# A change to a kernel

A Trainium2 kernel in raw Bass. Each change is traced through the code before it is run; then its result is given, and at the end why.

## The inputs

The reference program's inputs, by name, type and shape:

~~~text
x: float32 [4096, 512]
adj: int32 [4096, 4096]
L0_gnn_Wq: float32 [512, 512]
L0_gnn_bq: float32 [512]
L0_gnn_Wk: float32 [512, 512]
L0_gnn_bk: float32 [512]
L0_gnn_Wv: float32 [512, 512]
L0_gnn_bv: float32 [512]
L0_gnn_Wo: float32 [512, 512]
L0_gnn_bo: float32 [512]
L0_gnn_W1: float32 [2048, 512]
L0_gnn_b1: float32 [2048]
L0_gnn_W2: float32 [512, 2048]
L0_gnn_b2: float32 [512]
L0_gnn_ln1_g: float32 [512]
L0_gnn_ln1_b: float32 [512]
L0_gnn_ln2_g: float32 [512]
L0_gnn_ln2_b: float32 [512]
~~~

## The kernel

This version passes the check below. Parts that the changes do not touch are left out, as marked.

~~~python
import numpy as np
import concourse.bass as bass
from concourse import mybir
from contextlib import ExitStack
F32 = mybir.dt.float32
BF16 = mybir.dt.bfloat16
F16 = mybir.dt.float16
I32 = mybir.dt.int32
U32 = mybir.dt.uint32
ALU = mybir.AluOpType
ACT = mybir.ActivationFunctionType
AX = mybir.AxisListType
P = 128
N = 4096
D = 512
H = 8
DK = D // H
F = 2048
EPS = 1e-5
SCALE = DK ** -0.5
CD = D // P
CF = F // P
T = N // P
# ... lines 24 to 34 stand in the diff
LO = 64
HI = N // LO
REC_K, REC_ADJ, REC_REL, REC = 0, CK, 2 * CK, 3 * CK
REC_TILE = N // CK
def wait_alone(engine, passed, *waits):
# ... lines 40 to 46 stand in the diff
        ps = lambda name, shape: ctx.enter_context(nc.psum_tensor(f"qkv_{name}", shape, F32))
        w = [sb(f"w_{n}", [P, CD, D]) for n in "qkv"]
        bq = sb("bq", [P, CD])
        x = [sb(f"x_{b}", [P, CD, G]) for b in range(2)]
        q = [sb(f"q_{b}", [P, TG, CD, P]) for b in range(2)]
        kv = [sb(f"kv_{b}", [P, TG, 2, D]) for b in range(2)]
# ... lines 53 to 56 left out
        iota = sb("iota", [P, P])
        column = sb("column", [P, 1])
        iota_item = sb("iota_item", [P, IMAX])
# ... lines 60 to 67 left out
        before = sb("before", [P, TG])
# ... lines 69 to 72 left out
        hi = sb("hi", [P, T * B])
        lo = sb("lo", [P, T * B])
        oh_hi = [sb(f"oh_hi_{b}", [P, B, HI], F16) for b in range(2)]
        oh_lo = [sb(f"oh_lo_{b}", [P, B, LO], F16) for b in range(2)]
        oh_n = [sb(f"oh_n_{b}", [P, B, LO], F16) for b in range(2)]
        node = sb("node", [HI, T, LO])
        TQ = T // 4
# ... lines 80 to 88 stand in the diff
        cum = sb("cum", [P, T])
        rnd = sb("rnd", [P, IMAX // NB])
        q_ps = ps("q_ps", [P, 2, G])
        kv_ps = ps("kv_ps", [P, 4, D])
        l_ps = ps("l_ps", [P, 2, 512])
        BASE = 256
# ... lines 95 to 108 left out
        chain = sem("chain")
        placed = sem("placed")
        rec_done, rec_out = sem("rec_done"), sem("rec_out")
        passed = sem("passed")
        block = ctx.enter_context(nc.Block())
        @block.sync
        def _(sp):
            def load(t, half, n):
                src = a["adj_tab"][bass.ds(t * N, N), :].rearrange("(p b) q -> p b q", b=B)
                sp.dma_start(adj[:, n, :, :], src[:, half * HALF:(half + 1) * HALF, :]).then_inc(adj_in[n], 16)
            for n, name in enumerate(("wqT", "wkT", "wvT")):
                sp.dma_start(w[n][:, :, :], a[name].rearrange("(c p) o -> p c o", p=P)).then_inc(w_in, 16)
            sp.dma_start(bq[:, :], a["bq"]).then_inc(w_in, 16)
            for n in range(4):
                load(n // 2, n % 2, n)
            with sp.Fori(1, T // 2) as pair:
                for n in range(4):
                    wait_alone(sp, passed, (red_done, pair * 4 + n - 3))
                    load(pair * 2 + n // 2, n % 2, n)
            for n in range(4):
                sp.wait_ge(rec_done, n + 1)
                sp.dma_start(rec_tab[0:T * REC_TILE, :].rearrange("(t h r) w -> h t (r w)", h=HI, r=LO // CK)[:, n * TQ:(n + 1) * TQ, :],
                             rec[:, :, :, :].rearrange("h t r w -> h t (r w)")).then_inc(rec_out, 16)
            sp.wait_ge(rec_done, 5)
            sp.dma_start(rec_tab[T * REC_TILE:T * REC_TILE + P, :], pad[:, :]).then_inc(rec_out, 16)
            sp.wait_ge(rec_out, 16 * 5)
            for b in range(2):
                sp.wait_ge(q_out[b], 16 * NG // 2)
                sp.wait_ge(kv_out[b], 16 * NG // 2)
        @block.gpsimd
        def _(pool):
# ... lines 140 to 142 left out
            def store(g, b):
                wait_alone(pool, passed, (q_done, (g + 1) * CD))
                pool.dma_start(q_tab[bass.ds(g * G, G), :].rearrange("(t p) f -> p t f", p=P),
                               q[b][:, :, :, :].rearrange("p t c q -> p t (c q)")).then_inc(q_out[b], 16)
                wait_alone(pool, passed, (kv_done, (g + 1) * 2 * TG))
                pool.dma_start(kv_tab[bass.ds(g * G, G), :].rearrange("(t p) f -> p t f", p=P),
                               kv[b][:, :, :, :].rearrange("p t c q -> p t (c q)")).then_inc(kv_out[b], 16)
            def numbers(batch):
                for i in range(TG):
                    wait_alone(pool, passed, (lo_done, batch * TG + i + 1))
# ... lines 153 to 176 left out
        def _(pe):
            pe.wait_ge(w_in, 16 * 4)
            def lists(batch, i):
# ... lines 180 to 184 left out
                for n in range(B):
                    mm = pe.matmul(l_ps[0:HI, b, 0:LO], oh_hi[b][:, n, :], oh_n[b][:, n, :], start=n == 0, stop=n == B - 1)
                mm.then_inc(list_sum, 1)
            def group(g, b):
                first = isinstance(g, int) and g == 0
                pe.wait_ge(x_in[b], g * 8 + 16 - 8 * b)
                for c in range(CD):
                    if not (first and c < 2):
                        pe.wait_ge(q_done, g * CD + c - 1)
                    for i in range(CD):
                        mm = pe.matmul(q_ps[:, c % 2, :], w[0][:, i, c * P:(c + 1) * P], x[b][:, i, :],
                                       start=i == 0, stop=i == CD - 1)
                    mm.then_inc(q_sum, 1)
                for t in range(TG):
                    for n in range(2):
# ... lines 200 to 202 left out
                        for i in range(CD):
                            mm = pe.matmul(kv_ps[:, at % 4, :], x[b][:, i, t * P:(t + 1) * P], w[1 + n][:, i, :],
# ... lines 205 to 253 left out
        def _(dve):
            at = 0
            def link(ins):
                nonlocal at
                at = at + 1
                ins.then_inc(chain, 1)
                dve.wait_ge(chain, at)
# ... lines 261 to 266 left out
            def flags(t, n, seen):
                dve.wait_ge(adj_in[n], seen * 16 + 16)
                dve.tensor_reduce(red[:, n, :], adj[:, n, :, :], AX.X, ALU.max, apply_absolute_value=True).then_inc(red_done, 1)
# ... lines 270 to 272 left out
            def one_hot(batch, i):
# ... lines 274 to 276 left out
                wide = lambda ap: ap[:, bass.ds(t * B, B)].unsqueeze(2).broadcast_to([P, B, LO])
                counted = iota[:, 0:LO].unsqueeze(1).broadcast_to([P, B, LO])
                dve.tensor_tensor(oh_lo[b][:, :, :], wide(lo), counted, ALU.is_equal).then_inc(lo_done, 1)
                dve.tensor_tensor(oh_hi[b][:, :, :], wide(hi), counted, ALU.is_equal).then_inc(hi_done, 1)
            def places(n):
# ... lines 282 to 286 left out
                dve.tensor_reduce(cnt[:, :], marks, AX.X, ALU.add).then_inc(cnt_done, 1)
# ... lines 288 to 296 left out
                dve.tensor_copy(hi[:, bass.ds(n * (TG * B), TG * B)], flat(part_i)).then_inc(chain, 1)
                link(dve.tensor_scalar(place_i[:, :, :], place_i[:, :, :], LO - 1, None, op0=ALU.bitwise_and))
                dve.wait_ge(chain, at + 1)
                dve.tensor_copy(lo[:, bass.ds(n * (TG * B), TG * B)], flat(place_i)).then_inc(placed, 1)
# ... lines 301 to 312 left out
            with dve.Fori(2, NG) as n:
                batch(n)
            at = batch_from + NG * LINKS
            for i in range(TG):
                one_hot(NG - 1, i)
            link(dve.tensor_scalar(gi[:, :], total[:, :], float(KEYS - 1), None, op0=ALU.add))
# ... lines 319 to 327 stand in the diff
            link(dve.tensor_scalar(it_t0, it_nth, float(P), None, op0=ALU.mult))
            link(dve.scalar_tensor_tensor(it_t0, it_tile, float(REC_TILE), it_t0, op0=ALU.mult, op1=ALU.add))
# ... lines 330 to 337 stand in the diff
            link(dve.tensor_scalar(rounds[:, 1:2], gf[:, 0:1], -1.0, None, op0=ALU.add))
            link(dve.memset(pad[:, REC_K:REC_ADJ], 0))
            link(dve.memset(pad[:, REC_ADJ:REC_REL], T * N))
            link(dve.memset(pad[:, REC_REL:REC].bitcast(F32), -1.0))
            for n in range(4):
                last = (n + 1) * TQ
# ... lines 344 to 350 left out
                link(dve.tensor_tensor(r0, slot[:, :].unsqueeze(1).broadcast_to([HI, TQ, LO]), col(total[0:HI, n * TQ:last]), ALU.is_lt))
                link(dve.scalar_tensor_tensor(nd, nd, float(N // 2 + 1), r0, op0=ALU.add, op1=ALU.mult))
                link(dve.tensor_scalar(part(REC_K), r4(nd), -1.0, 0.0, op0=ALU.add, op1=ALU.max))
                link(dve.tensor_scalar(r0, nd, 0.0, None, op0=ALU.is_equal))
                link(dve.tensor_tensor(r0, r0, col(tile_c[:, 1, n * TQ:last]), ALU.mult))
                link(dve.tensor_tensor(r1, nd, col(tile_c[:, 0, n * TQ:last]), ALU.add))
                link(dve.tensor_tensor(part(REC_ADJ), r4(r0), r4(r1), ALU.add))
# ... lines 358 to 364 stand in the diff
        ps = lambda name, shape: ctx.enter_context(nc.psum_tensor(f"att_{name}", shape, F32))
        sem = lambda name: ctx.enter_context(nc.semaphore(f"att_{name}"))
        sems = lambda name: [sem(f"{name}_{b}") for b in range(NB)]
        ident = sb("ident", [P, P])
        iota = sb("iota", [P, P])
        bk = sb("bk", [P, CD])
        index = ring("index", [P, 2], I32)
        index_out = ring("index_out", [P, 1], I32)
        rec = ring("rec", [P, REC], I32)
        kv = ring("kv", [P, CK, 2 * D])
        adj = ring("adj", [P, CK, P], I32)
        qT = ring("qT", [P, CD, P])
        maskT = ring("maskT", [P, CK, P])
# ... lines 378 to 398 stand in the diff
        index_done = sem("index_done")
        out_index = sem("out_index")
        ctx_stored = sem("ctx_stored")
        maskT_done = sem("maskT_done")
        tr_done = sem("tr_done")
        tr_read = sem("tr_read")
        s_done = sem("s_done")
        s_read = sem("s_read")
        stat_done = sem("stat_done")
        alpha_done = sem("alpha_done")
        p_done = sem("p_done")
        pT_done = sem("pT_done")
# ... lines 411 to 423 stand in the diff
                self.i = self.k * NB + self.b
                self.first = isinstance(self.k, int) and self.k == 0
                self.uses = self.k * 16 + 16
            def ahead(self, n):
                return Item(self.k, self.b + n)
        def each_step(engine, step, count):
# ... lines 430 to 435 left out
        def _(sp):
            sp.dma_start(ident[:, :], ident_in).then_inc(const_in, 16)
            sp.dma_start(iota[:, :], iota_in).then_inc(const_in, 16)
            sp.dma_start(bk[:, :], b_k).then_inc(const_in, 16)
        @block.gpsimd
        def _(pool):
            count = pool.value_load(rounds[0:1, 0:1], min_val=2, max_val=ROUNDS)
            last = pool.value_load(rounds[0:1, 1:2], min_val=1, max_val=ROUNDS - 1)
            def gather(out, src, index):
                return pool.indirect_dma_start(out=out, out_offset=None, in_=src,
                                               in_offset=bass.IndirectOffsetOnAxis(ap=index.bitcast(U32), axis=0))
            def load_rec(it):
                if not it.first:
                    wait_alone(pool, passed,
# ... lines 450 to 454 left out
                wait_alone(pool, passed, (index_done, it.i + 1))
                gather(rec[it.b][:, :], rec_tab, index[it.b][:, 0:1]).then_inc(rec_in[it.b], 16)
            def load_adj(it):
                wait_alone(pool, passed, (rec_in[it.b], it.uses))
                for c in range(CK):
# ... lines 460 to 485 stand in the diff
            load(Item(0, 1))
# ... lines 487 to 493 stand in the diff
                    wait_alone(pool, passed, (kv_in[b], (count + 1) * (16 * CK)), (q_in[b], count * 16 + 16))
        @block.tensor
        def _(pe):
            pe.wait_ge(const_in, 48)
            count = pe.value_load(rounds[0:1, 0:1], min_val=2, max_val=ROUNDS)
            def unless_first(it, before, value, semaphore):
                if not (it.first and it.b == 0 and before < 2):
                    pe.wait_ge(semaphore, value)
            def tr(it, n):
                if n == 0:
                    pe.wait_ge(maskT_done, it.i + 1)
                if n == 1:
                    pe.wait_ge(kv_in[it.b], it.uses * CK)
                if n == 0 and not (it.first and it.b == 0):
# ... lines 508 to 555 stand in the diff
            act.wait_ge(const_in, 48)
            count = act.value_load(rounds[0:1, 0:1], min_val=2, max_val=ROUNDS)
# ... lines 558 to 614 stand in the diff
                dve.wait_ge(chain, at)
            def masks(it, at):
                dve.wait_ge(rec_in[it.b], it.uses)
                dve.wait_ge(adj_in[it.b], it.uses * CK)
                if not it.first:
                    dve.wait_ge(tr_done, (it.i - NB) * TR + 1)
                for c in range(CK):
                    dve.scalar_tensor_tensor(maskT[it.b][:, c, :], iota[:, :], rec[it.b][:, REC_REL + c:REC_REL + c + 1].bitcast(F32),
                                             adj[it.b][:, c, :], op0=ALU.is_equal, op1=ALU.add).then_inc(chain, 1)
# ... lines 624 to 682 stand in the diff
def feed_forward(nc, x_rows, ctx_rows, woT, w1T, w2T, b_v, b_o, b_1, b_2, g_1, be_1, g_2, be_2, ident_in, out):
    with ExitStack() as ctx:
        sb = lambda name, shape, dt=F32: ctx.enter_context(nc.sbuf_tensor(f"ff_{name}", shape, dt))
        sem = lambda name: ctx.enter_context(nc.semaphore(f"ff_{name}"))
        ident = sb("ident", [P, P])
        wo = sb("wo", [P, CD, D])
        w1 = sb("w1", [P, CD, F])
        w2 = sb("w2", [P, CF, D])
        b1 = sb("b1", [P, CF])
# ... lines 692 to 698 stand in the diff
        h1T = sb("h1T", [P, CD, G])
        hid = sb("hid", [P, CF, G])
        ob = sb("ob", [P, TG, D])
        bn = sb("bn", [P, TG, 6])
        mv = sb("mv", [P, TG, 2])
# ... lines 704 to 709 left out
        tr_ps = ctx.enter_context(nc.psum_tensor("ff_tr_ps", [P, 2, G], F32))
        row_ps = ctx.enter_context(nc.psum_tensor("ff_row_ps", [P, 4, D], F32))
        hid_ps = ctx.enter_context(nc.psum_tensor("ff_hid_ps", [P, 2, G], F32))
        w_in = sem("w_in")
        cx_in = [sem(f"cx_in_{b}") for b in range(2)]
        x_in = sem("x_in")
        tr_done, tr_read = sem("tr_done"), sem("tr_read")
        row_done, row_read = sem("row_done"), sem("row_read")
        hid_done, hid_read = sem("hid_done"), sem("hid_read")
# ... lines 719 to 724 stand in the diff
        block = ctx.enter_context(nc.Block())
        first = lambda g: isinstance(g, int) and g == 0
        @block.sync
        def _(sp):
            sp.dma_start(ident[:, :], ident_in).then_inc(w_in, 16)
            sp.dma_start(wo[:, :, :], woT.rearrange("(c p) o -> p c o", p=P)).then_inc(w_in, 16)
            for n, v in enumerate((b_o, g_1, be_1, b_2, g_2, be_2)):
                sp.dma_start(vec[:, n, :], v.rearrange("(a o) -> a o", a=1).broadcast_to([P, D])).then_inc(w_in, 16)
            sp.dma_start(b1[:, :], b_1).then_inc(w_in, 16)
            sp.dma_start(bv[:, :], b_v).then_inc(w_in, 16)
# ... lines 735 to 742 stand in the diff
                sp.dma_start(xr[:, :, :], rows(x_rows, g)).then_inc(x_in, 16)
            def store(g):
                wait_alone(sp, passed, (ob_done, (g + 1) * TG))
                sp.dma_start(rows(out, g), ob[:, :, :]).then_inc(stored, 16)
            load(0, 0)
            load_x(0)
            sp.dma_start(w1[:, :, :], w1T.rearrange("(c p) o -> p c o", p=P)).then_inc(w_in, 16)
            sp.dma_start(w2[:, :, :], w2T.rearrange("(c p) o -> p c o", p=P)).then_inc(w_in, 16)
# ... lines 751 to 760 left out
            sp.wait_ge(stored, 16 * NG)
# ... lines 762 to 768 left out
        def _(pe):
            pe.wait_ge(w_in, 16 * 12)
            def tr(at, src, c):
                if not (isinstance(at, int) and at < 2):
                    pe.wait_ge(tr_read, at - 1)
                for t in range(TG):
# ... lines 775 to 783 stand in the diff
                        pe.wait_ge(row_read, row_at(g, 0, t) - 1)
                    for i in range(CD):
                        mm = pe.matmul(row_ps[:, t % 2, :], cxT[:, i, t * P:(t + 1) * P], wo[:, i, :],
                                       start=i == 0, stop=i == CD - 1)
                    mm.then_inc(row_done, 1)
            def hidden(g, b):
# ... lines 790 to 793 left out
                pe.wait_ge(tr_read, (g + 1) * 2 * CD)
                for f in range(CF):
                    pe.wait_ge(hid_read, g * CF + f + 1)
                    for i in range(CD):
                        mm = pe.matmul(hid_ps[:, f % 2, :], w1[:, i, f * P:(f + 1) * P], h1T[:, i, :],
                                       start=i == 0, stop=i == CD - 1)
                    mm.then_inc(hid_done, 1)
            def out_rows(g):
                pe.wait_ge(hid_read, (g + 1) * CF + 2)
                for t in range(TG):
                    pe.wait_ge(row_read, row_at(g, 1, t) - 1)
                    for i in range(CF):
                        mm = pe.matmul(row_ps[:, 2 + t % 2, :], hid[:, i, t * P:(t + 1) * P], w2[:, i, :],
                                       start=i == 0, stop=i == CF - 1)
                    mm.then_inc(row_done, 1)
# ... lines 809 to 821 left out
        def _(act):
# ... lines 823 to 825 left out
            def tr(g, kind, out):
                for c in range(CD):
                    act.wait_ge(tr_done, g * 2 * CD + kind * CD + c + 1)
                    bias = bv[:, c:c + 1] if kind == 0 else zero[:, :]
                    act.activation(out[:, c, :], tr_ps[:, c % 2, :], ACT.Identity, bias=bias).then_inc(tr_read, 1)
            def root(g, kind, t):
                mean_var, rstd = ((mv, rs), (mv2, rs2))[kind]
                act.wait_ge(var_done, row_at(g, kind, t) + 1)
                act.activation(rstd[:, t, :], mean_var[:, t, 1:2], ACT.Sqrt, bias=eps[:, :]).then_inc(root_done, 1)
# ... lines 835 to 845 left out
            def hidden(g):
# ... lines 847 to 852 left out
                for f in range(CF):
                    act.wait_ge(hid_done, g * CF + f + 1)
                    act.activation(hid[:, f, :], hid_ps[:, f % 2, :], ACT.Relu, bias=b1[:, f:f + 1]).then_inc(hid_read, 1)
# ... lines 856 to 867 left out
        def _(dve):
# ... lines 869 to 871 left out
            def norm(at, rows, out, stat, mean_var, rstd, gain, shift, sem_done, root_at):
                def link(ins):
                    nonlocal at
                    at = at + 1
                    ins.then_inc(chain, 1)
                    dve.wait_ge(chain, at)
                at = at + 1
                dve.bn_stats(stat, rows).then_inc(chain, 1)
                wait_alone(dve, passed, (chain, at))
                dve.bn_aggr(mean_var, stat).then_inc(var_done, 1)
                dve.wait_ge(root_done, root_at)
                link(dve.reciprocal(rstd, rstd))
                link(dve.tensor_scalar(rows, rows, mean_var[:, 0:1], rstd, op0=ALU.subtract, op1=ALU.mult))
                link(dve.tensor_tensor(rows, rows, vec[:, gain, :], ALU.mult))
                dve.tensor_tensor(out, rows, vec[:, shift, :], ALU.add).then_inc(sem_done, 1)
            CH1 = 6
            def chain_at(g, kind, t):
# ... lines 889 to 894 stand in the diff
                    dve.tensor_tensor(xr[:, t, :], xr[:, t, :], vec[:, BO, :], ALU.add).then_inc(chain, 1)
                    dve.wait_ge(chain, at + 1)
                    dve.wait_ge(row_done, row_at(g, 0, t) + 1)
                    dve.tensor_tensor(xr[:, t, :], xr[:, t, :], row_ps[:, t % 2, :], ALU.add).then_inc(row_read, 1)
                    dve.wait_ge(row_read, row_at(g, 0, t) + 1)
                    if t == 0 and not (isinstance(g, int) and g < 2):
                        dve.wait_ge(tr_done, (g - 1) * 2 * CD)
                    norm(at + 1, xr[:, t, :], h1[b][:, t, :], bn[:, t, :], mv[:, t, :], rs[:, t, :], G1, BE1, h1_done, row_at(g, 0, t) + 1)
                    dve.wait_ge(h1_done, g * TG + t + 1)
                    dve.sem_inc(chain, 1)
            def out_rows(g, b):
                for t in range(TG):
                    at = chain_at(g, 1, t)
                    dve.tensor_tensor(h1[b][:, t, :], h1[b][:, t, :], vec[:, B2, :], ALU.add).then_inc(chain, 1)
                    dve.wait_ge(chain, at + 1)
                    dve.wait_ge(row_done, row_at(g, 1, t) + 1)
                    dve.tensor_tensor(h1[b][:, t, :], h1[b][:, t, :], row_ps[:, 2 + t % 2, :], ALU.add).then_inc(row_read, 1)
# ... lines 912 to 915 left out
                    dve.sem_inc(chain, 1)
# ... lines 917 to 922 left out
            attn_rows(NG - 1, 1)
            out_rows(NG - 2, 0)
            out_rows(NG - 1, 1)
def layer(nc, a):
    dram = lambda name, shape, dt=F32: nc.dram_tensor(name, shape, dt, kind="Internal").ap()
# ... lines 928 to 939 stand in the diff
    p = np.arange(P)
    t = np.arange(T)
    own = p[:, None] * B // P == t[None, :]
    return {
        "ident": np.eye(P, dtype=np.float32),
        "iota": np.tile(np.arange(P, dtype=np.float32), (P, 1)),
        "iota_item": np.tile(np.arange(IMAX, dtype=np.float32), (P, 1)),
# ... lines 947 to 976 left out
~~~

## The check

Each version is built for the chip and then run in the instruction-level simulator with its race detector on. The run must end, and the outputs must be finite and agree with the reference within bounds. A version can fail by a data race, a semaphore race, a deadlock, NaN or inf, wrong values, a read of memory that it has not written, or a refusal by the build. The simulator fills memory that was never written with NaN and refuses most reads of bytes that still belong to an earlier tile. The race detector takes semaphore waits and drains, with what follows from them, as order. Queue order serves between TensorE's matmuls and transposes, except in the row-tile case below; on another engine it does not order a compute instruction's write after an earlier compute instruction's read, whatever the distance. It also counts as data races, when nothing orders them, two engines on one PSUM bank and 32-partition quadrant, reads included; two matmuls from different row tiles of one tiling mode into one bank and quadrant; and two Pool instructions in which different Q7 cores both read or both write the same 16 partitions, the cores being counted from each operand's start partition. A wait on an engine's compute instruction covers its earlier compute instructions. Most reads of SBUF or PSUM bytes last written under another tensor's name are refused, padding included.

## Change 1, to the kernel above

~~~diff
--- before.py
+++ after.py
@@ -24,11 +24,14 @@
 G = 512
 NG = N // G
 TG = G // P
-CK = 4
+CK = 2
 KEYS = CK * P
 MASKED = -8e9
 RESET = 1e30
-NB = 3
+BANK = 512
+HB = BANK // KEYS
+U = H // HB
+NB = 4
 ROUNDS = (T * (N // KEYS) + NB - 1) // NB
 IMAX = (ROUNDS + 2) * NB
 B = N // P
@@ -40,7 +43,7 @@
     for semaphore, value in waits:
         engine.wait_ge(semaphore, value)
         engine.sem_inc(passed, 1)
-def project_and_list(nc, a, q_tab, kv_tab, rec_tab, it_index, it_merge, rounds):
+def project_and_list(nc, a, q_tab, kv_tab, rec_tab, it_index, it_reset, rounds):
     with ExitStack() as ctx:
         sb = lambda name, shape, dt=F32: ctx.enter_context(nc.sbuf_tensor(f"qkv_{name}", shape, dt))
         sem = lambda name: ctx.enter_context(nc.semaphore(f"qkv_{name}"))
@@ -80,9 +83,10 @@
         rec = sb("rec", [HI, TQ, LO // CK, REC], I32)
         r0, r1 = (found[0:HI, n * TQ * LO:(n + 1) * TQ * LO].rearrange("h (t l) -> h t l", l=LO) for n in range(2))
         adj_flat = adj[:, :, :, :].rearrange("p n b q -> p (n b q)")
-        past = adj_flat.bitcast(BF16)[:, 0:IMAX * T].rearrange("p (i t) -> p i t", t=T)
+        IH = IMAX // 2
+        past = adj_flat.bitcast(BF16)[:, 0:IH * T].rearrange("p (i t) -> p i t", t=T)
         it_tile, it_same, it_nth, it_t0, it_t1 = (
-            adj_flat.bitcast(F32)[:, IMAX * T // 2 + n * IMAX:IMAX * T // 2 + (n + 1) * IMAX] for n in range(5))
+            adj_flat.bitcast(F32)[:, IH * T // 2 + n * IMAX:IH * T // 2 + (n + 1) * IMAX] for n in range(5))
         pad = sb("pad", [P, REC], I32)
         gi = sb("gi", [P, T], I32)
         gf = sb("gf", [P, T])
@@ -319,9 +323,10 @@
             link(dve.tensor_scalar(gi[:, :], gi[:, :], KEYS.bit_length() - 1, None, op0=ALU.arith_shift_right))
             link(dve.tensor_copy(gf[:, :], gi[:, :]))
             link(dve.tensor_tensor_scan(cum[:, :], ones[:, 0:T], gf[:, :], 0.0, op0=ALU.mult, op1=ALU.add))
-            link(dve.tensor_tensor(past, cum[:, :].unsqueeze(1).broadcast_to([P, IMAX, T]),
-                                   iota_item[:, :].unsqueeze(2).broadcast_to([P, IMAX, T]), ALU.is_le))
-            link(dve.tensor_reduce(it_tile, past, AX.X, ALU.add))
+            for n in range(2):
+                link(dve.tensor_tensor(past, cum[:, :].unsqueeze(1).broadcast_to([P, IH, T]),
+                                       iota_item[:, n * IH:(n + 1) * IH].unsqueeze(2).broadcast_to([P, IH, T]), ALU.is_le))
+                link(dve.tensor_reduce(it_tile[:, n * IH:(n + 1) * IH], past, AX.X, ALU.add))
             link(dve.memset(it_same, 0.0))
             link(dve.tensor_tensor(it_same[:, 1:IMAX], it_tile[:, 1:IMAX], it_tile[:, 0:IMAX - 1], ALU.is_equal))
             link(dve.tensor_tensor_scan(it_nth, ones[:, 0:IMAX], it_same, 0.0, op0=ALU.add, op1=ALU.mult))
@@ -330,8 +335,8 @@
             link(dve.tensor_scalar(it_index[:, 0, :], it_t0, float(T * REC_TILE), column[:, 0:1], op0=ALU.min, op1=ALU.add))
             link(dve.tensor_scalar(it_t1, it_tile, float(T - 1), float(P), op0=ALU.min, op1=ALU.mult))
             link(dve.tensor_scalar(it_index[:, 1, :], it_t1, column[:, 0:1], None, op0=ALU.add))
-            link(dve.scalar_tensor_tensor(it_merge[:, 0, :], it_tile, T - 0.5, it_same, op0=ALU.is_gt, op1=ALU.max))
-            link(dve.tensor_scalar(it_merge[:, 1, :], it_merge[:, 0, :], -1.0, RESET, op0=ALU.add, op1=ALU.mult))
+            link(dve.scalar_tensor_tensor(it_t0, it_tile, T - 0.5, it_same, op0=ALU.is_gt, op1=ALU.max))
+            link(dve.tensor_scalar(it_reset[:, :], it_t0, -1.0, RESET, op0=ALU.add, op1=ALU.mult))
             link(dve.tensor_scalar(rnd[:, :], iota_item[:, 0:IMAX:NB], cum[:, T - 1:T], None, op0=ALU.is_lt))
             link(dve.tensor_reduce(gf[:, 0:1], rnd[:, :], AX.X, ALU.add))
             link(dve.tensor_copy(rounds[:, 0:1], gf[:, 0:1]))
@@ -358,7 +363,7 @@
                 link(dve.tensor_tensor(part(REC_REL).bitcast(F32), r4(nd), r4(col(tile_c[:, 2, n * TQ:last])), ALU.add))
                 dve.sem_inc(rec_done, 1)
             dve.sem_inc(rec_done, 1)
-def attend(nc, adj_tab, q_tab, kv_tab, rec_tab, it_index, it_merge, rounds, b_k, ctx_out, ident_in, iota_in):
+def attend(nc, adj_tab, q_tab, kv_tab, rec_tab, it_index, it_reset, rounds, b_k, ctx_out, ident_in, iota_in):
     with ExitStack() as ctx:
         sb = lambda name, shape, dt=F32: ctx.enter_context(nc.sbuf_tensor(f"att_{name}", shape, dt))
         ring = lambda name, shape, dt=F32: [sb(f"{name}_{b}", shape, dt) for b in range(NB)]
@@ -378,21 +383,17 @@
         mask = ring("mask", [P, KEYS])
         kT = ring("kT", [P, CD, KEYS])
         s = ring("s", [P, H, KEYS])
-        pT = sb("pT", [P, 2, CK, P])
+        pT = sb("pT", [P, 2, HB * CK, P])
         gmax = ring("gmax", [P, H])
-        mold = sb("mold", [P, H])
-        mrun = sb("mrun", [P, H])
+        mrun = ring("mrun", [P, H])
         mdiff = ring("mdiff", [P, H])
         negm = ring("negm", [P, H])
         alpha = ring("alpha", [P, H])
         gsum = ring("gsum", [P, H])
-        lrun = sb("lrun", [P, H])
-        rinv = sb("rinv", [P, H])
-        orun = sb("orun", [P, H, DK])
-        cout = ring("cout", [P, D])
-        tr_ps = ps("tr_ps", [P, 2, KEYS])
-        s_ps = ps("s_ps", [P, 2, KEYS])
-        pT_ps = ps("pT_ps", [P, 2, KEYS])
+        orun = ring("orun", [P, H, DK + 1])
+        tr_ps = ps("tr_ps", [P, 2, BANK])
+        s_ps = ps("s_ps", [P, 2, BANK])
+        pT_ps = ps("pT_ps", [P, 2, BANK])
         o_ps = ps("o_ps", [P, 2, D])
         const_in = sem("const_in")
         rec_in, kv_in, adj_in, q_in = sems("rec_in"), sems("kv_in"), sems("adj_in"), sems("q_in")
@@ -411,13 +412,12 @@
         pT_read = sem("pT_read")
         pv_done = sem("pv_done")
         o_done = sem("o_done")
-        c_done = sem("c_done")
         init = sem("init")
         chain = sem("chain")
         passed = sem("passed")
         block = ctx.enter_context(nc.Block())
-        HH = H // 2
-        TR = 1 + CD
+        HH, UH = H // 2, U // 2
+        TR = 1 + CD // HB
         class Item:
             def __init__(self, k, b):
                 self.k, self.b = k + b // NB, b % NB
@@ -460,26 +460,26 @@
                     gather(adj[it.b][:, c, :], adj_tab, rec[it.b][:, REC_ADJ + c:REC_ADJ + c + 1]).then_inc(adj_in[it.b], 16)
             def load(it):
                 if not it.first:
-                    wait_alone(pool, passed, (s_done, (it.i - NB + 1) * H))
+                    wait_alone(pool, passed, (s_done, (it.i - NB + 1) * U))
                 gather(qT[it.b][:, :, :].rearrange("p c q -> p (c q)"), q_tab, index[it.b][:, 1:2]).then_inc(q_in[it.b], 16)
                 if not it.first:
-                    wait_alone(pool, passed, (pv_done, (it.i - NB + 1) * H))
+                    wait_alone(pool, passed, (pv_done, (it.i - NB + 1) * U))
                 for c in range(CK):
                     gather(kv[it.b][:, c, :], kv_tab, rec[it.b][:, REC_K + c:REC_K + c + 1]).then_inc(kv_in[it.b], 16)
             def store(it):
                 if not (it.first and it.b == 0):
                     wait_alone(pool, passed, (ctx_stored, it.i * 16))
                 pool.tensor_copy(index_out[it.b][:, :], it_index[:, 1, bass.ds(it.i, 1)]).then_inc(out_index, 1)
-                wait_alone(pool, passed, (out_index, it.i + 1), (c_done, it.i * 2 + 2))
+                wait_alone(pool, passed, (out_index, it.i + 1), (o_done, it.i + 1))
                 pool.indirect_dma_start(out=ctx_out, out_offset=bass.IndirectOffsetOnAxis(ap=index_out[it.b][:, :].bitcast(U32), axis=0),
-                                        in_=cout[it.b][:, :], in_offset=None).then_inc(ctx_stored, 16)
+                                        in_=orun[it.b][:, :, :].rearrange("p h d -> p (h d)"), in_offset=None).then_inc(ctx_stored, 16)
             def step(it):
                 load_rec(it.ahead(3))
                 load(it.ahead(2))
                 load_adj(it.ahead(3))
                 if not (it.first and it.b == 0):
                     store(Item(it.k - 1 if it.b == 0 else it.k, NB - 1 if it.b == 0 else it.b - 1))
-            for b in range(NB):
+            for b in range(3):
                 load_rec(Item(0, b))
                 load_adj(Item(0, b))
             load(Item(0, 0))
@@ -487,7 +487,7 @@
             each_step(pool, step, count)
             store(Item(last, NB - 1))
             wait_alone(pool, passed, (ctx_stored, count * (16 * NB)))
-            for b in range(NB):
+            for b in range(3):
                 wait_alone(pool, passed, (rec_in[b], count * 16 + 16))
                 wait_alone(pool, passed, (adj_in[b], (count + 1) * (16 * CK)))
                 if b < 2:
@@ -508,48 +508,54 @@
                     pe.wait_ge(tr_read, it.i * TR)
                 if n:
                     unless_first(it, n, it.i * TR + n - 1, tr_read)
-                for c in range(CK):
-                    src = maskT[it.b][:, c, :] if n == 0 else kv[it.b][:, c, (n - 1) * P:n * P]
-                    mm = pe.transpose(tr_ps[:, n % 2, c * P:(c + 1) * P], src, ident[:, :])
+                for j in range(1 if n == 0 else HB):
+                    at = ((n - 1) * HB + j) * P
+                    for c in range(CK):
+                        src = maskT[it.b][:, c, :] if n == 0 else kv[it.b][:, c, at:at + P]
+                        mm = pe.transpose(tr_ps[:, n % 2, (j * CK + c) * P:(j * CK + c + 1) * P], src, ident[:, :])
                 mm.then_inc(tr_done, 1)
-            def scores(it, h):
-                if h == 0:
+            def scores(it, u):
+                if u == 0:
                     pe.wait_ge(q_in[it.b], it.uses)
-                if h % 2 == 0:
-                    pe.wait_ge(tr_read, it.i * TR + h // 2 + 2)
-                unless_first(it, h, it.i * H + h - 1, s_read)
-                r = (h % 2) * DK
-                pe.matmul(s_ps[:, h % 2, :], qT[it.b][r:r + DK, h // 2, :], kT[it.b][r:r + DK, h // 2, :],
-                          start=True, stop=True).then_inc(s_done, 1)
-            def probT(it, h):
-                pe.wait_ge(p_done, it.i * H + h + 1)
-                unless_first(it, h, it.i * H + h - 1, pT_read)
-                for c in range(CK):
-                    mm = pe.transpose(pT_ps[:, h % 2, c * P:(c + 1) * P], s[it.b][:, h, c * P:(c + 1) * P], ident[:, :])
+                pe.wait_ge(tr_read, it.i * TR + (u * HB // 2 // HB) + 2)
+                unless_first(it, u, it.i * U + u - 1, s_read)
+                for j in range(HB):
+                    h = u * HB + j
+                    rows = slice(h % 2 * DK, h % 2 * DK + DK)
+                    mm = pe.matmul(s_ps[:, u % 2, j * KEYS:(j + 1) * KEYS], qT[it.b][rows, h // 2, :],
+                                   kT[it.b][rows, h // 2, :], start=True, stop=True)
+                mm.then_inc(s_done, 1)
+            def probT(it, u):
+                pe.wait_ge(p_done, it.i * U + u + 1)
+                unless_first(it, u, it.i * U + u - 1, pT_read)
+                for n in range(HB * CK):
+                    h, c = u * HB + n // CK, n % CK
+                    mm = pe.transpose(pT_ps[:, u % 2, n * P:(n + 1) * P], s[it.b][:, h, c * P:(c + 1) * P], ident[:, :])
                 mm.then_inc(pT_done, 1)
-            def values(it, h):
-                pe.wait_ge(pT_read, it.i * H + h + 1)
-                if h % HH == 0 and not (it.first and it.b == 0):
-                    pe.wait_ge(o_done, it.i * 2 + h // HH - 1)
-                for c in range(CK):
-                    mm = pe.matmul(o_ps[:, h // HH, (h % HH) * DK:(h % HH + 1) * DK], pT[:, h % 2, c, :],
+            def values(it, u):
+                pe.wait_ge(pT_read, it.i * U + u + 1)
+                if u == 0 and not (it.first and it.b < 2):
+                    pe.wait_ge(o_done, it.i - 1)
+                for n in range(HB * CK):
+                    h, c = u * HB + n // CK, n % CK
+                    mm = pe.matmul(o_ps[:, it.b % 2, h * DK:(h + 1) * DK], pT[:, u % 2, n, :],
                                    kv[it.b][:, c, D + h * DK:D + (h + 1) * DK], start=c == 0, stop=c == CK - 1)
                 mm.then_inc(pv_done, 1)
             def step(it):
                 nxt = it.ahead(1)
-                for n in range(H + 2):
-                    if n < TR:
-                        tr(nxt, n)
-                    if n < H:
+                tr(nxt, 0)
+                for n in range(U + 1):
+                    if n + 1 < TR:
+                        tr(nxt, n + 1)
+                    if n < U:
                         probT(it, n)
-                    if 1 <= n <= H:
+                    if n:
+                        scores(nxt, n - 1)
                         values(it, n - 1)
-                    if n >= 2:
-                        scores(nxt, n - 2)
             for n in range(TR):
                 tr(Item(0, 0), n)
-            for h in range(H):
-                scores(Item(0, 0), h)
+            for u in range(U):
+                scores(Item(0, 0), u)
             each_step(pe, step, count)
         @block.scalar
         def _(act):
@@ -558,57 +564,61 @@
             def tr(it, n):
                 act.wait_ge(tr_done, it.i * TR + n + 1)
                 if n == 0 and not it.first:
-                    act.wait_ge(s_read, (it.i - NB + 1) * H)
+                    act.wait_ge(s_read, (it.i - NB + 1) * U)
                 if n == 1 and not it.first:
-                    act.wait_ge(s_done, (it.i - NB + 1) * H)
-                src = tr_ps[:, n % 2, :]
+                    act.wait_ge(s_done, (it.i - NB + 1) * U)
                 if n == 0:
-                    act.activation(mask[it.b][:, :], src, ACT.Copy).then_inc(tr_read, 1)
-                else:
-                    act.activation(kT[it.b][:, n - 1, :], src, ACT.Identity, bias=bk[:, n - 1:n]).then_inc(tr_read, 1)
+                    act.activation(mask[it.b][:, :], tr_ps[:, 0, 0:KEYS], ACT.Copy).then_inc(tr_read, 1)
+                    return
+                for j in range(HB):
+                    c = (n - 1) * HB + j
+                    ins = act.activation(kT[it.b][:, c, :], tr_ps[:, n % 2, j * KEYS:(j + 1) * KEYS], ACT.Identity, bias=bk[:, c:c + 1])
+                ins.then_inc(tr_read, 1)
             def alphas(it, half):
                 hs = slice(HH * half, HH * half + HH)
                 act.wait_ge(stat_done, it.i * 2 + half + 1)
                 if half == 0 and not it.first:
-                    act.wait_ge(o_done, (it.i - NB + 1) * 2)
+                    act.wait_ge(o_done, it.i - NB + 1)
                 act.activation(alpha[it.b][:, hs], mdiff[it.b][:, hs], ACT.Exp, scale=SCALE).then_inc(alpha_done, 1)
-            def probs(it, h):
-                if h % HH == 0:
-                    alphas(it, h // HH)
-                act.activation(s[it.b][:, h, :], s[it.b][:, h, :], ACT.Exp, bias=negm[it.b][:, h:h + 1], scale=SCALE,
-                               accum_out=gsum[it.b][:, h:h + 1]).then_inc(p_done, 1)
-            def probT(it, h):
-                act.wait_ge(pT_done, it.i * H + h + 1)
-                if not (it.first and it.b == 0 and h < 2):
-                    act.wait_ge(pv_done, it.i * H + h - 1)
-                act.activation(pT[:, h % 2, :, :].rearrange("p c q -> p (c q)"), pT_ps[:, h % 2, :], ACT.Copy)\
+            def probs(it, u):
+                if u % UH == 0:
+                    alphas(it, u // UH)
+                for h in range(u * HB, (u + 1) * HB):
+                    ins = act.activation(s[it.b][:, h, :], s[it.b][:, h, :], ACT.Exp, bias=negm[it.b][:, h:h + 1], scale=SCALE,
+                                         accum_out=gsum[it.b][:, h:h + 1])
+                ins.then_inc(p_done, 1)
+            def probT(it, u):
+                act.wait_ge(pT_done, it.i * U + u + 1)
+                if not (it.first and it.b == 0 and u < 2):
+                    act.wait_ge(pv_done, it.i * U + u - 1)
+                act.activation(pT[:, u % 2, :, :].rearrange("p c q -> p (c q)"), pT_ps[:, u % 2, :], ACT.Copy)\
                    .then_inc(pT_read, 1)
             def step(it):
                 nxt = it.ahead(1)
-                for n in range(H + 2):
-                    if n < TR:
-                        tr(nxt, n)
-                    if n < H:
+                tr(nxt, 0)
+                for n in range(U + 1):
+                    if n + 1 < TR:
+                        tr(nxt, n + 1)
+                    if n < U:
                         probT(it, n)
-                    if n < HH:
-                        probs(it, HH + n)
-                    if n >= 6:
-                        probs(nxt, n - 6)
+                    if n < UH:
+                        probs(it, UH + n)
+                    if n > UH:
+                        probs(nxt, n - UH - 1)
             for n in range(TR):
                 tr(Item(0, 0), n)
-            for h in range(HH):
-                probs(Item(0, 0), h)
+            for u in range(UH):
+                probs(Item(0, 0), u)
             each_step(act, step, count)
         @block.vector
         def _(dve):
-            dve.memset(mrun[:, :], 0.0).then_inc(init, 1)
-            dve.memset(lrun[:, :], 0.0).then_inc(init, 1)
-            dve.memset(orun[:, :, :], 0.0).then_inc(init, 1)
-            dve.wait_ge(init, 3)
+            dve.memset(mrun[NB - 1][:, :], 0.0).then_inc(init, 1)
+            dve.memset(orun[NB - 1][:, :, :], 0.0).then_inc(init, 1)
+            dve.wait_ge(init, 2)
             dve.wait_ge(const_in, 48)
             count = dve.value_load(rounds[0:1, 0:1], min_val=2, max_val=ROUNDS)
-            STAT, MASK, MERGE = 4, CK, 4
-            PER = 2 * STAT + MASK + 2 * MERGE
+            STAT, MASK, MERGE = 3, CK, 1
+            PER = 2 * STAT + MASK + MERGE
             AHEAD = 2 * MASK + 2 * STAT
             def link(ins, at):
                 ins.then_inc(chain, 1)
@@ -624,59 +634,56 @@
                 dve.wait_ge(chain, at + CK)
                 dve.tensor_scalar(maskT[it.b][:, :, :], maskT[it.b][:, :, :], 0.0, MASKED, op0=ALU.is_equal, op1=ALU.mult)\
                    .then_inc(maskT_done, 1)
-            def scores(it, h):
-                if h == 0:
+            def scores(it, u):
+                if u == 0:
                     dve.wait_ge(tr_read, it.i * TR + 1)
                     if not it.first:
-                        dve.wait_ge(pT_done, (it.i - NB + 1) * H)
-                wait_alone(dve, passed, (s_done, it.i * H + h + 1))
-                dve.tensor_tensor_reduce(out=s[it.b][:, h, :], in0=s_ps[:, h % 2, :], in1=mask[it.b][:, :], scale=1.0,
-                                         scalar=-3e38, op0=ALU.add, op1=ALU.max,
-                                         accum_out=gmax[it.b][:, h:h + 1]).then_inc(s_read, 1)
+                        dve.wait_ge(pT_done, (it.i - NB + 1) * U)
+                wait_alone(dve, passed, (s_done, it.i * U + u + 1))
+                for j in range(HB):
+                    h = u * HB + j
+                    ins = dve.tensor_tensor_reduce(out=s[it.b][:, h, :], in0=s_ps[:, u % 2, j * KEYS:(j + 1) * KEYS], in1=mask[it.b][:, :],
+                                                   scale=1.0, scalar=-3e38, op0=ALU.add, op1=ALU.max,
+                                                   accum_out=gmax[it.b][:, h:h + 1])
+                ins.then_inc(s_read, 1)
             def stats(it, half, at):
                 hs = slice(HH * half, HH * half + HH)
-                dve.wait_ge(s_read, it.i * H + HH * half + HH)
+                old, new = mrun[(it.b - 1) % NB][:, hs], mrun[it.b][:, hs]
+                reset = it_reset[:, bass.ds(it.i, 1)]
+                dve.wait_ge(s_read, it.i * U + UH * half + UH)
                 if half == 0 and not it.first:
-                    dve.wait_ge(p_done, (it.i - NB + 1) * H)
-                link(dve.tensor_scalar(mold[:, hs], mrun[:, hs], it_merge[:, 0, bass.ds(it.i, 1)],
-                                       it_merge[:, 1, bass.ds(it.i, 1)], op0=ALU.mult, op1=ALU.add), at + 1)
-                link(dve.tensor_tensor(mrun[:, hs], mold[:, hs], gmax[it.b][:, hs], ALU.max), at + 2)
-                link(dve.tensor_tensor(mdiff[it.b][:, hs], mold[:, hs], mrun[:, hs], ALU.subtract), at + 3)
-                link(dve.tensor_scalar(negm[it.b][:, hs], mrun[:, hs], -SCALE, None, op0=ALU.mult), at + 4)
+                    dve.wait_ge(p_done, (it.i - NB + 1) * U)
+                link(dve.scalar_tensor_tensor(new, old, reset, gmax[it.b][:, hs], op0=ALU.add, op1=ALU.max), at + 1)
+                dve.scalar_tensor_tensor(mdiff[it.b][:, hs], old, reset, new, op0=ALU.add, op1=ALU.subtract).then_inc(chain, 1)
+                link(dve.tensor_scalar(negm[it.b][:, hs], new, -SCALE, None, op0=ALU.mult), at + 3)
                 dve.sem_inc(stat_done, 1)
-            def merge(it, half, at):
-                hs = slice(HH * half, HH * half + HH)
-                wide = lambda ap: ap[:, hs].unsqueeze(2).broadcast_to([P, HH, DK])
-                dve.wait_ge(p_done, it.i * H + HH * half + HH)
-                dve.wait_ge(alpha_done, it.i * 2 + half + 1)
-                link(dve.tensor_tensor(lrun[:, hs], lrun[:, hs], alpha[it.b][:, hs], ALU.mult), at + 1)
-                link(dve.tensor_tensor(lrun[:, hs], lrun[:, hs], gsum[it.b][:, hs], ALU.add), at + 2)
-                link(dve.reciprocal(rinv[:, hs], lrun[:, hs]), at + 3)
-                link(dve.tensor_tensor(orun[:, hs, :], orun[:, hs, :], wide(alpha[it.b]), ALU.mult), at + 4)
-                dve.wait_ge(pv_done, it.i * H + HH * half + HH)
-                dve.tensor_tensor(orun[:, hs, :], orun[:, hs, :],
-                                  o_ps[:, half, 0:HH * DK].rearrange("p (h d) -> p h d", d=DK), ALU.add).then_inc(o_done, 1)
-                dve.wait_ge(o_done, it.i * 2 + half + 1)
-                if half == 0 and not it.first:
+            def merge(it, at):
+                old, new = orun[(it.b - 1) % NB], orun[it.b]
+                dve.wait_ge(alpha_done, it.i * 2 + 2)
+                if not it.first:
                     dve.wait_ge(ctx_stored, (it.i - NB + 1) * 16)
-                dve.tensor_tensor(cout[it.b][:, :].rearrange("p (h d) -> p h d", d=DK)[:, hs, :], orun[:, hs, :],
-                                  wide(rinv), ALU.mult).then_inc(c_done, 1)
+                link(dve.tensor_tensor(new[:, :, :], old[:, :, :], alpha[it.b][:, :].unsqueeze(2).broadcast_to([P, H, DK + 1]), ALU.mult), at + 1)
+                dve.wait_ge(p_done, (it.i + 1) * U)
+                dve.tensor_tensor(new[:, :, DK:DK + 1], new[:, :, DK:DK + 1], gsum[it.b][:, :].unsqueeze(2), ALU.add)
+                dve.wait_ge(pv_done, (it.i + 1) * U)
+                dve.tensor_tensor(new[:, :, 0:DK], new[:, :, 0:DK], o_ps[:, it.b % 2, :].rearrange("p (h d) -> p h d", d=DK), ALU.add)\
+                   .then_inc(o_done, 1)
+                dve.wait_ge(o_done, it.i + 1)
             def step(it):
                 nxt, at = it.ahead(1), it.i * PER + AHEAD
-                for n in range(2, H + 2):
-                    scores(nxt, n - 2)
-                    if n == 3:
-                        masks(it.ahead(2), at)
-                    if n == 5:
-                        stats(nxt, 0, at + MASK)
-                    if n == 7:
-                        merge(it, 0, at + MASK + STAT)
-                stats(nxt, 1, at + MASK + STAT + MERGE)
-                merge(it, 1, at + MASK + 2 * STAT + MERGE)
+                scores(nxt, 0)
+                masks(it.ahead(2), at)
+                for u in range(1, UH):
+                    scores(nxt, u)
+                stats(nxt, 0, at + MASK)
+                for u in range(UH, U):
+                    scores(nxt, u)
+                stats(nxt, 1, at + MASK + STAT)
+                merge(it, at + MASK + 2 * STAT)
             masks(Item(0, 0), 0)
             masks(Item(0, 1), MASK)
-            for h in range(H):
-                scores(Item(0, 0), h)
+            for u in range(U):
+                scores(Item(0, 0), u)
             for half in range(2):
                 stats(Item(0, 0), half, 2 * MASK + half * STAT)
             each_step(dve, step, count)
@@ -692,7 +699,9 @@
         bv = sb("bv", [P, CD])
         BO, G1, BE1, B2, G2, BE2 = range(6)
         vec = sb("vec", [P, 6, D])
-        cx = [sb(f"cx_{b}", [P, TG, D]) for b in range(2)]
+        cx = [sb(f"cx_{b}", [P, TG, H, DK + 1]) for b in range(2)]
+        rl = sb("rl", [P, TG, H])
+        cn = sb("cn", [P, TG, D])
         xr = sb("xr", [P, TG, D])
         cxT = sb("cxT", [P, CD, G])
         h1 = [sb(f"h1_{b}", [P, TG, D]) for b in range(2)]
@@ -719,6 +728,7 @@
         h1_done, ob_done = sem("h1_done"), sem("ob_done")
         var_done, root_done = sem("var_done"), sem("root_done")
         chain = sem("chain")
+        rl_done, cn_done = sem("rl_done"), sem("cn_done")
         eps_set = sem("eps_set")
         stored = sem("stored")
         passed = sem("passed")
@@ -735,8 +745,8 @@
             rows = lambda ap, g: ap[bass.ds(g * G, G), :].rearrange("(t p) f -> p t f", p=P)
             def load(g, b):
                 if not (isinstance(g, int) and g < 2):
-                    wait_alone(sp, passed, (tr_done, (g - 2) * 2 * CD + CD))
-                sp.dma_start(cx[b][:, :, :], rows(ctx_rows, g)).then_inc(cx_in[b], 16)
+                    wait_alone(sp, passed, (cn_done, g - 1))
+                sp.dma_start(cx[b][:, :, :, :].rearrange("p t h d -> p t (h d)"), rows(ctx_rows, g)).then_inc(cx_in[b], 16)
             def load_x(g):
                 if not first(g):
                     wait_alone(sp, passed, (h1_done, g * TG))
@@ -775,9 +785,9 @@
                     mm = pe.transpose(tr_ps[:, c % 2, t * P:(t + 1) * P], src[:, t, c * P:(c + 1) * P], ident[:, :])
                 mm.then_inc(tr_done, 1)
             def attn_rows(g, b):
-                pe.wait_ge(cx_in[b], 16 * (g // 2 + 1) if isinstance(g, int) else (g - b) * 8 + 16)
+                pe.wait_ge(cn_done, g + 1)
                 for c in range(CD):
-                    tr(g * 2 * CD + c, cx[b], c)
+                    tr(g * 2 * CD + c, cn, c)
                 pe.wait_ge(tr_read, g * 2 * CD + CD)
                 for t in range(TG):
                     if not (first(g) and t < 2):
@@ -889,6 +899,15 @@
                 base = row_at(g, kind, t)
                 return base * CH1
             def attn_rows(g, b):
+                dve.wait_ge(cx_in[b], g * 8 + 16 - 8 * b)
+                dve.reciprocal(rl[:, :, :], cx[b][:, :, :, DK]).then_inc(rl_done, 1)
+                dve.wait_ge(rl_done, g + 1)
+                if not first(g):
+                    dve.wait_ge(tr_done, (g - 1) * 2 * CD + CD)
+                for t in range(TG):
+                    ins = dve.tensor_tensor(cn[:, t, :].rearrange("p (h d) -> p h d", d=DK), cx[b][:, t, :, 0:DK],
+                                            rl[:, t, :].unsqueeze(2).broadcast_to([P, H, DK]), ALU.mult)
+                ins.then_inc(cn_done, 1)
                 dve.wait_ge(x_in, (g + 1) * 16)
                 for t in range(TG):
                     at = chain_at(g, 0, t)
@@ -928,12 +947,12 @@
     q_tab = dram("q_tab", [N, D])
     kv_tab = dram("kv_tab", [N, 2 * D])
     rec_tab = dram("rec_tab", [T * REC_TILE + P, REC], I32)
-    ctx_rows = dram("ctx_rows", [N, D])
+    ctx_rows = dram("ctx_rows", [N, H * (DK + 1)])
     with (nc.sbuf_tensor("it_index", [P, 2, IMAX], I32) as it_index,
-          nc.sbuf_tensor("it_merge", [P, 2, IMAX], F32) as it_merge,
+          nc.sbuf_tensor("it_reset", [P, IMAX], F32) as it_reset,
           nc.sbuf_tensor("rounds", [P, 2], I32) as rounds):
-        project_and_list(nc, a, q_tab, kv_tab, rec_tab, it_index, it_merge, rounds)
-        attend(nc, a["adj_tab"], q_tab, kv_tab, rec_tab, it_index, it_merge, rounds, a["bk"], ctx_rows, a["ident"], a["iota"])
+        project_and_list(nc, a, q_tab, kv_tab, rec_tab, it_index, it_reset, rounds)
+        attend(nc, a["adj_tab"], q_tab, kv_tab, rec_tab, it_index, it_reset, rounds, a["bk"], ctx_rows, a["ident"], a["iota"])
     feed_forward(nc, a["x"], ctx_rows, a["woT"], a["w1T"], a["w2T"], a["bv"], a["bo"], a["b1"], a["b2"], a["g1"], a["be1"],
                  a["g2"], a["be2"], a["ident"], a["out"])
 def constants():
~~~

### Trace

1. The hunks, in order.
- Constants: `CK` 4→2, so `KEYS`=256. `NB` 3→4. New `BANK`=512, `HB`=2, `U`=4. `ROUNDS`=128, `IMAX`=520.
- `project_and_list`: `it_merge` becomes `it_reset`. `past` is built in two halves of `IH`=260.
- `attend` buffers: `mrun` and `orun` become rings, and `orun` gains a 65th column. `mold`, `lrun`, `rinv`, `cout` go. `tr_ps`, `s_ps`, `pT_ps` keep two banks each, now holding two heads per bank.
- Semaphores: `c_done` goes. `o_done` counts once per item. `s_done`, `s_read`, `p_done`, `pT_done`, `pT_read`, `pv_done` count units of two heads. `TR`=3.
- Pool: waits rescaled, the store reads `orun`, the prologue covers three items.
- TensorE, ScalarE, VectorE: loops rewritten over units.
- `feed_forward`: `cx` is [P,4,8,65], with new `rl`, `cn`, `rl_done`, `cn_done`. `ctx_rows` is [N,520].

2. The listing overlay. `past` takes 260·32 bf16 = 16640 bytes, and five vectors of 520 F32 take 10400, so 27040 in all. The F32 offset `IH * T // 2` = 4160 words is 16640 bytes, just after `past`. `adj` holds 4·16·128·4 = 32768 bytes if `HALF` is B/2 = 16, so this fits. Does the second half overwrite `past` while the first reduce reads it? Both instructions go through `link`, which waits on `chain`, so no.

3. Reset values. `it_t0` is 1 for a continued or padding item and 0 for a tile's first item, so `it_reset` is 0 or -1e30. At item 0, `mrun[3]`=0 by memset, `new = max(0 - 1e30, gmax)` = gmax, and `mdiff` is about -1e30, so `alpha` is exp of a huge negative, 0. `orun[3]` is memset too, so 0·0 is finite. No NaN arises here.

4. The `chain` counts. One item adds masks 2, stats 3+3, merge 1 = 9, and `PER` = 2·3+2+1 = 9. `AHEAD` = 4+6 = 10 matches two prologue masks and two stats. In `stats`, `mdiff` increments to at+2 without a wait, and `negm` waits for at+3. Neither reads the other's output, and the wait covers both. Counts agree.

5. Transposes. At n=1, `at` = 0 and 128, filling columns 0..511 of bank 1; at n=2, `at` = 256 and 384, filling bank 0. ScalarE copies c = 0,1 then 2,3. `scores` waits for `tr_read` i·3 + u//2 + 2: u=0 and 1 need chunks 0 and 1 (value 2), u=2 and 3 need chunks 2 and 3 (value 3). Sound. These transposes use all 128 source partitions, so they take one row tile.

6. Score matmuls. The lines are:
`rows = slice(h % 2 * DK, h % 2 * DK + DK)`
`mm = pe.matmul(s_ps[:, u % 2, j * KEYS:(j + 1) * KEYS], qT[it.b][rows, h // 2, :], ...)`
For u=0: j=0 gives h=0, rows 0..63, bank 0 columns 0..255. j=1 gives h=1, rows 64..127, bank 0 columns 256..511. Both outputs span all 128 partitions, hence all four quadrants.

7. Is something ordering those two matmuls? The waits `q_in`, `tr_read` and `unless_first(... s_read)` all stand before the `for j in range(HB)` loop. Inside the loop there is no wait and no increment; `mm.then_inc(s_done, 1)` follows only the second. The removed code used `s_ps[:, h % 2, :]` with `r = (h % 2) * DK`, so rows 0..63 always went to bank 0 and rows 64..127 always to bank 1. That pairing is gone.

8. Does queue order serve instead? The Trainium skill's TensorE page says the row tile follows where the operands start in SBUF: partition 0 and partition 64 are two row tiles of 64 rows. Its PSUM page says different row tiles may not access the same bank at once, with software left to synchronize, and that such writes into one bank and quadrant raise the collision error. Disjoint columns do not help, because the rule is by bank and quadrant. The check states the same exception to TensorE queue order. This is a conflict at the first `scores(Item(0, 0), 0)`, in every unit of every item. It is followed to failure.

9. Unit to unit. u=2 returns to bank 0 after `s_read` ≥ i·4+1, that is after VectorE read unit 0, which followed `s_done` of its last matmul. That reuse is ordered; the fault lies within the unit.

10. `values`: n runs 0..3 over two heads, each head's group finishing before the next starts, in disjoint columns of bank `it.b % 2`. The start flag clears bits, not data, so finished heads survive. Contraction is over all 128 partitions. Reuse at item 2 waits for `o_done` ≥ 1, set after merge of item 0 read that bank. Closed.

11. `merge`: `link` orders the scaling before both adds. The gsum add touches column 64 and the `o_ps` add columns 0..63, so they are disjoint, and `dve.wait_ge(o_done, it.i + 1)` covers both. At item 4, `ctx_stored` ≥ 16 shows that item 0 left `orun[0]`. The store waits for `o_done` ≥ i+1. Closed.

12. Progress. PE reaches `scores(nxt,0)` at n=1 and `scores(nxt,1)` at n=2. VectorE then does stats half 0, and ScalarE takes `probs(nxt,0)` only at n=3. `probs(it,2)` needs half 1 of an item whose scores ended in the previous step. Pool's last step, item (count-1, 3), loads recs for (count, 2), matching the `range(3)` tail. No cycle appears in the printed lines; the wait at the head of `load_rec` is left out.

13. `feed_forward`. `cn` is rewritten at g after `tr_done` ≥ (g-1)·8+4, the last transpose of the earlier `cn`. `cx` reload waits for `cn_done` ≥ g-1, which means group g-2 is consumed. `cx_in` for g=0, 1, 2 is 16, 16, 32. `rl` is written before `rl_done` ≥ g+1. Printed buffers total roughly 194 KB (w1, w2 and hid 32768 bytes each), below 208 KiB by a wide margin.

14. Weighing. The score matmuls write one bank and all its quadrants from two row tiles with nothing between them. That is certain on every schedule and met at the first item, before any output. No operand refusal or other fault showed in the printed lines. The forecast is a data race on the banks of `s_ps`.

Verdict before the run: it fails with a data race (chance of passing: 4 in 100).

### Result

The version failed with a data race.

~~~text
PsumBankConflict: PSUM bank conflict (core 0): PE WRITE(att_s_ps) and the earlier PE WRITE(att_s_ps) both use PSUM bank 2, partitions 0-31, and nothing orders them: the earlier instruction is PE instruction #1435 and engine PE is only synchronized with PE instructions through #1430. PSUM collision: two Tensor Engine matmuls from different row tiles (stationary operands at SBUF partitions 0 and 64, tiling mode 64x128) write the same PSUM bank quadrant (partitions 0-127 and 0-127) without ordering. The PE array runs different row tiles of one tiling mode concurrently; on trn2 this is NRT error 1004 (PSUM_COLLISION) at 4 or more fp32 columns per matmul and silently wrong sums at 1-2 columns.
Prior Instruction I-2665 :  PE Matmult wait:S[att_tr_read]>=2 out=[dt.float32@att_s_ps_set:[[1024, 128], [1, 256]]] in=[dt.float32@att_kT_0_set:[[1024, 64], [1, 256]], dt.float32@att_qT_0_set:[[512, 64], [1, 128]]] start_tensor_calc=True stop_tensor_calc=True tile_size=(64, 128) tile_position=(0, 0) 
Current Instruction I-2666 :  PE Matmult out=[dt.float32@att_s_ps_set+256:[[1024, 128], [1, 256]]] in=[dt.float32@att_kT_0_set+65536:[[1024, 64], [1, 256]], dt.float32@att_qT_0_set+32768:[[512, 64], [1, 128]]] start_tensor_calc=True stop_tensor_calc=True tile_size=(64, 128) tile_position=(64, 0)  update:S[att_s_done]++1
~~~

## Trying a fix

Steps 6 to 8 found this fault. Instructions #1435 and the matmul after it are heads 0 and 1 of unit 0: `kT_0` and `qT_0` at partitions 0 and 64, outputs at columns 0 and 256 of PSUM bank 2. A unit must instead pair heads of one parity, in TensorE and VectorE alike.

~~~diff
--- before.py
+++ after.py
@@ -521,5 +521,5 @@
                 unless_first(it, u, it.i * U + u - 1, s_read)
                 for j in range(HB):
-                    h = u * HB + j
+                    h = u // 2 * 2 * HB + 2 * j + u % 2
                     rows = slice(h % 2 * DK, h % 2 * DK + DK)
                     mm = pe.matmul(s_ps[:, u % 2, j * KEYS:(j + 1) * KEYS], qT[it.b][rows, h // 2, :],
@@ -642,5 +642,5 @@
                 wait_alone(dve, passed, (s_done, it.i * U + u + 1))
                 for j in range(HB):
-                    h = u * HB + j
+                    h = u // 2 * 2 * HB + 2 * j + u % 2
                     ins = dve.tensor_tensor_reduce(out=s[it.b][:, h, :], in0=s_ps[:, u % 2, j * KEYS:(j + 1) * KEYS], in1=mask[it.b][:, :],
                                                    scale=1.0, scalar=-3e38, op0=ALU.add, op1=ALU.max,
~~~

Score units become heads 0,2; 1,3; 4,6; 5,7, so each `s_ps` bank sees one row tile. Units 0 and 1 still fill half 0 and need only chunks 0 and 1, so the `tr_read` and `stats` waits hold. Later stages keep consecutive pairs, which start after their half's statistics. No count or buffer changes. The remaining risk is a second fault that the early race hid, in the merge, a left-out wait or `feed_forward`. Chance of passing: 87 in 100.

The patched version passed the check.

The run confirms the cure in the simulator; the patched version was not run on a chip. Each bank of `s_ps` now takes one row tile, with no wait or buffer added and two heads per bank kept. Nothing of the change is given up. "A unit must instead pair heads of one parity" is too strong: a semaphore wait between the two matmuls would also have ordered them. No other printed place needs the mapping, since `probT` and `values` use all 128 partitions.

## Why change 1 failed

The PSUM page of the Trainium skill gives the deciding rule, and the check applies it: two matmuls from different row tiles of one tiling mode may not write one bank and quadrant unordered, and queue order does not serve there. Before the change, `s_ps[:, h % 2, :]` with `r = (h % 2) * DK` gave each row tile its own bank.

On a chip, the PSUM page measures error 1004 at four or more fp32 columns; here each matmul writes 256.

The trace in hindsight. The forecast was right, and steps 6 to 8 decided it. One aside in step 1 is false, though nothing rests on it: a bank of `tr_ps` holds not two heads but two 128-column chunks of K, which is four heads (or, at n=0, the mask). Step 2 rests on a left-out `HALF`, as it says with "if"; step 12 leaves the wait at the head of `load_rec` open, and step 13 sums printed buffers only. The trace named no second fault. The patched version keeps the reset, `o_ps`, merge and feed-forward lines of steps 3, 10, 11 and 13, so its pass speaks for those closings in the simulator, and likewise for step 12's doubt about a deadlock.

To carry over. When small-contraction matmuls are regrouped to share a PSUM bank, check the start partition of each one's SBUF operands: those of one tiling mode in one bank and quadrant need the same row tile, or a wait or an explicit drain between them, even when their columns are disjoint.
